# A change to a kernel

A Trainium2 kernel in raw Bass. Each change is traced through the code before it is run; then its result is given, and at the end why.

## The inputs

The reference program's inputs, by name, type and shape:

~~~text
L0_attn_x: float32 [4, 512, 128]
L0_attn_W_state: float32 [128, 128]
L0_attn_b_state: float32 [128]
L0_attn_W_gate: float32 [128, 128]
L0_attn_b_gate: float32 [128]
L0_ffn_ln1_w: float32 [128]
L0_ffn_ln1_b: float32 [128]
L0_ffn_in_proj_w: float32 [384, 128]
L0_ffn_in_proj_b: float32 [384]
L0_ffn_out_proj_w: float32 [128, 128]
L0_ffn_out_proj_b: float32 [128]
L0_ffn_ln2_w: float32 [128]
L0_ffn_ln2_b: float32 [128]
L0_ffn_router_w: float32 [8, 128]
L0_ffn_w1: float32 [8, 128, 256]
L0_ffn_w2: float32 [8, 256, 128]
L1_attn_w_qkv: float32 [128, 3072]
L1_attn_b_qkv: float32 [3072]
L1_attn_w_out: float32 [1024, 128]
L1_attn_b_out: float32 [128]
L1_ffn_Wp1: float32 [128, 128]
L1_ffn_bp1: float32 [128]
L1_ffn_Wp2: float32 [128, 8]
L1_ffn_bp2: float32 [8]
L1_ffn_W1: float32 [8, 128, 256]
L1_ffn_b1: float32 [8, 256]
L1_ffn_W2: float32 [8, 256, 128]
L1_ffn_b2: float32 [8, 128]
L1_ffn_Wo: float32 [128, 128]
L1_ffn_bo: float32 [128]
~~~

## The kernel

This version passes the check below. Parts that the changes do not touch are left out, as marked.

~~~python
from contextlib import ExitStack
import numpy as np
import concourse.bass as bass
from concourse import mybir
ALU = mybir.AluOpType
ACT = mybir.ActivationFunctionType
F32 = mybir.dt.float32
F32R = mybir.dt.float32r
I32 = mybir.dt.int32
X = mybir.AxisListType.X
P = 128
B, T, D = 4, 512, 128
CH = T // P
BD = B * D
H0, HD0 = 16, 8
E = 8
F = 256
FT = F // P
H1, HD1 = 16, 64
PAIRS = H1 // 2
UNIT = 256
UNITS = B * T // UNIT
TB = P // H1
KB = UNIT // TB
MB = KB // 4
VECTOR_SPREADS = (4, 6)
OB = MB // 2
EPS = 1e-5
NEG = -3.0e38
MASKED = -1.0e30
XNT_STEP = (0, 19, 28, 37)
PX_STEP = (0, 27, 35, 46)
ATT_EXP_STEP = (53, 69, 88, 105)
ATTT_STEP = (98, 120, 143, 168)
H2T_STEP = (134, 151, 174, 194)
ROUTER_EXP_STEP = 204
MOE_STEP = 207
MOE_PERIOD = 9
GATE_TANH_STEP = [MOE_STEP + MOE_PERIOD * c + 1 for c in range(CH)]
MOE_LAG = 20
FREE_US = 0.3
COPY_BANKS = 2
COPIES = ([(kind, c) for c in range(CH) for kind in ("xnT", "px")]
          + [("attT", 0), ("attT", 1), ("h2T", 0), ("attT", 2), ("h2T", 1), ("attT", 3), ("h2T", 2), ("h2T", 3)])
COPY_AT = {use: n for n, use in enumerate(COPIES)}
MISC_BANKS = 4
MISC = ([("bias", 0, 0)] + [("qkv", 0, b) for b in range(B)] + [("qkv", 1, b) for b in range(B)]
# ... lines 48 to 50 left out
MISC_AT = {use: n for n, use in enumerate(MISC)}
def build(nc, ins, out):
    with ExitStack() as ctx:
        def sb(name, *shape, dt=F32):
            return ctx.enter_context(nc.sbuf_tensor(name, list(shape), dt))
        def sem(name):
            return ctx.enter_context(nc.semaphore(name))
        bank = [ctx.enter_context(nc.psum_tensor(f"bank{i}", [P, 512], F32)) for i in range(8)]
        first = ExitStack()
        def first_sb(name, *shape):
            return first.enter_context(nc.sbuf_tensor(name, list(shape), F32))
# ... lines 62 to 94 left out
        def over(tensor, shape, first=0):
            flat = tensor[:]
            while len(flat.shape) > 2:
                free = "abcd"[:len(flat.shape) - 1]
                flat = flat.rearrange(f"p {' '.join(free)} -> p {' '.join(free[:-2])} ({free[-2]} {free[-1]})")
            names = "abcd"[:len(shape)]
            flat = flat[:, first:first + int(np.prod(shape))]
            return flat.rearrange(f"p ({' '.join(names)}) -> p {' '.join(names)}", **dict(zip(names, shape)))
# ... lines 103 to 137 left out
        xn2_tok = over(xnT, (CH, B, D))
        xn2T = sb("xn2T", P, UNITS + 1, UNIT)
        a1 = sb("a1", P, B)
        rt = sb("rt", 1, 6, B, E)
# ... lines 142 to 190 left out
        xn2T_done = sem("xn2T_written")
        halved = sem("w_out_halved")
        bc_done = sem("scaled_biases_ready")
        p1_ready = sem("policy_hidden_ready")
# ... lines 195 to 201 left out
        o_ready = sem("ffn1_out_ready")
        z1_ready = sem("ffn1_sum_ready")
        tz1_ready = sem("ffn1_tanh_ready")
        mix1_ready = sem("ffn1_gate_ready")
# ... lines 206 to 208 left out
        xc = sb("xc", P, UNIT)
        posb = sb("posb", P, PAIRS, P)
        vt = over(xn_tok, (2, H1 * HD1))
        vb = over(w2, (KB, HD1))
        sc1 = over(heads_words, (KB, H1), CH * B * 3 * D + UNIT * H1)
        m1 = over(heads_words, (3, KB), CH * B * 3 * D + UNIT * H1 + KB * H1)
        pex = over(w1, (4, 4, P)).rearrange("p r k (t g) -> p r k t g", t=TB)
        ptT = over(heads_words, (2, 4, P))
        onT = over(z_tok, (UNIT, PAIRS))
        v_dram = nc.dram_tensor("v_by_token", (2, P, H1 * HD1), F32, kind="Internal").ap()
        S, TR, O, PR = bank[0:2], bank[2:4], [bank[4], bank[7]], bank[5:7]
        FB = [bank[2], bank[3], bank[4], bank[7]]
        YB = bank[0:4]
        QB = [bank[5], bank[4], bank[5], bank[4]]
        KB4 = [bank[6], bank[7], bank[6], bank[5]]
        VB = [bank[0], bank[1], bank[6], bank[5]]
        w_split = sem("w_qkv_split")
        halves_ready = sem("unit_split")
        empty_unit = sem("empty_unit_ready")
        masks_in = sem("masks_loaded")
        xc_ready = sem("unit_staged")
        posb_ready = sem("positions_ready")
        q_ready = sem("q_projected")
        q_free = sem("q_copied")
        k_ready = sem("k_projected")
        k_free = sem("k_copied")
        v_ready = sem("v_projected")
        v_free = sem("v_copied")
# ... lines 237 to 258 left out
        def tile_of(t, n):
            return t[:].rearrange("p c b d -> p (c b) d")[:, bass.ds(n, 1), :].rearrange("p a d -> p (a d)")
        def wait_spread(engine, u, m):
            if m in VECTOR_SPREADS:
                engine.wait_ge(spread_v, len(VECTOR_SPREADS) * u + VECTOR_SPREADS.index(m) + 1)
            else:
                others = [n for n in range(MB) if n not in VECTOR_SPREADS]
                engine.wait_ge(spread_p, len(others) * u + others.index(m) + 1)
        def copy_of(n, half, h):
            src = O[n % 2][half * HD1:(half + 1) * HD1, :].rearrange("p (k t q h) -> p k t q h", k=4, t=TB, h=2)
            dst = onT[h * HD1:(h + 1) * HD1, n * 64:(n + 1) * 64, :].rearrange("p (k j t) q -> p k j (t q)", k=4, j=2)
            return dst[:, :, half, :], src[:, :, :, :, h].rearrange("p k t q -> p k (t q)")
        block = ctx.enter_context(nc.Block())
        def misc_bank(use):
            return bank[3 + MISC_AT[use] % MISC_BANKS]
        def turn_bank(c):
            return bank[7] if c < CH - 1 else bank[1]
        def copy_bank(use):
            return bank[1 + COPY_AT[use] % COPY_BANKS]
        @block.sync
        def _(sp):
# ... lines 280 to 303 left out
            def v_store():
                sp.dma_start(v_dram.rearrange("b p n -> p b n"), vt[:]).then_inc(v_out, 16)
            def v_load():
                sp.dma_start(vb[:], v_dram.rearrange("b (k t) (g d) -> (t g) (b k) d", t=TB, d=HD1)
                             ).then_inc(v_in, 16)
            def y_store(u):
                sp.dma_start(out[bass.ds(u, 1), :, :, :].rearrange("u b p d -> p (u b) d"),
                             s_all[:].rearrange("p c b d -> p (c b) d")[:, bass.ds(2 * u, 2), :]).then_inc(d_out, 16)
# ... lines 312 to 323 left out
            with sp.Fori(0, UNITS - 1) as u:
# ... lines 325 to 335 left out
                y_store(u)
            sp.wait_ge(v_in, 16 * UNITS)
            sp.wait_ge(xc_ready, 16 * (UNITS + 1))
            sp.wait_ge(y_done, 2 * UNITS)
            y_store(UNITS - 1)
            sp.wait_ge(d_out, 16 * UNITS)
        N_EARLY, N_MOE, N_LATE = 7 * 16, 2 * 16, 12 * 16
        @block.gpsimd
        def _(gp):
# ... lines 345 to 354 left out
            def own(ins_):
                steps[0] += 1
                ins_.then_inc(pool, 1)
                gp.wait_ge(pool, steps[0])
            def deviation(ln, c):
                gp.wait_ge(var_ready, ln * CH + c + 1)
                nc.gpsimd.tensor_tensor(rstd[:, ln, c, :], var[:, ln, c, :], exps[:], ALU.pow).then_inc(rstd_ready, 1)
            def second_norm(c):
                gp.wait_ge(rstd_ready, c + 1)
                own(nc.gpsimd.tensor_tensor(again[:, c, :], mv[:, 0, c, :, 1], rstd[:, 0, c, :], ALU.mult))
                own(nc.gpsimd.tensor_tensor(again[:, c, :], again[:, c, :], rstd[:, 0, c, :], ALU.mult))
                own(nc.gpsimd.tensor_scalar(again[:, c, :], again[:, c, :], EPS, None, ALU.add))
                nc.gpsimd.tensor_tensor(again[:, c, :], again[:, c, :], exps[:], ALU.pow).then_inc(again_ready, 1)
# ... lines 368 to 377 left out
            def qk_products(c):
                gp.wait_ge(misc_free, MISC_AT[("qkv", c, B - 1)] + 1)
                n = 0
                for s in range(B):
                    q = qkv[:, c, s:s + 1, 0:D].broadcast_to([P, s + 1, D])
                    ins_ = nc.gpsimd.tensor_tensor(prod[:, c, n:n + s + 1, :], q, qkv[:, c, 0:s + 1, D:2 * D], ALU.mult)
                    n += s + 1
                ins_.then_inc(qk_prod, 1)
            def pv_products(c):
                gp.wait_ge(prob_ready, c + 1)
                n = 0
                for s in range(B):
                    for u in range(s + 1):
                        prb = sc[:, c, s, u, :].unsqueeze(2).broadcast_to([P, H0, HD0])
                        dst = att[:, c, 0, :] if s == 0 else prod[:, c, n, :]
                        ins_ = nc.gpsimd.tensor_tensor(
                            dst.rearrange("p (h d) -> p h d", h=H0), prb,
                            qkv[:, c, u, 2 * D:3 * D].rearrange("p (h d) -> p h d", h=H0), ALU.mult)
                        n += 1
                ins_.then_inc(pv_prod, 1)
            def plus_bias(c):
                gp.wait_ge(normed, c + 1)
                nc.gpsimd.tensor_tensor(
                    xnb[:, c], xn_tok[:, c], rows0[:, 3 * D:4 * D].unsqueeze(1).broadcast_to([P, B, D]),
                    ALU.add).then_inc(xnb_ready, 1)
# ... lines 403 to 421 left out
            def positions_of(chunk):
                nc.gpsimd.tensor_tensor(posb[:], chunk.broadcast_to([P, PAIRS, P]),
                                        bqk[:, 1, :].unsqueeze(2).broadcast_to([P, PAIRS, P]),
                                        ALU.add).then_inc(posb_ready, 1)
            positions_of(pos[:, 0:1, :])
            nc.gpsimd.memset(xn2T[:, UNITS, :], 0.0).then_inc(empty_unit, 1)
            for c in range(CH):
                deviation(2, c)
# ... lines 430 to 435 left out
            def spread_pool(u, m):
                gp.wait_ge(turned, u * MB + m + 1)
                nc.gpsimd.tensor_tensor(
                    pex[:, m % 4], sc1[:, 4 * m:4 * m + 4, :].unsqueeze(2).broadcast_to([P, 4, TB, H1]),
                    own_token[:].unsqueeze(1).unsqueeze(3).broadcast_to([P, 4, TB, H1]), ALU.mult).then_inc(spread_p, 1)
            def output(u, b):
                s = tile_of(s_all, 2 * u + b)
                gp.wait_ge(s_free, 2 * u + b + 3)
                nc.gpsimd.tensor_tensor(s, s, tile_of(z1, 2 * u + b), ALU.mult).then_inc(gated, 1)
                gp.wait_ge(gated, 2 * u + b + 1)
                nc.gpsimd.tensor_tensor(s, s, tile_of(x_tok, 2 * u + b), ALU.add).then_inc(y_done, 1)
            gp.wait_ge(k_free, 4)
            positions_of(pos[:, 1:2, :])
            with gp.Fori(0, UNITS - 1) as u:
                gp.wait_ge(prob, u + 1)
                for m in range(4):
                    spread_pool(u, m)
                gp.wait_ge(k_free, 4 * u + 8)
                positions_of(pos[:, bass.ds(u + 2, 1), :])
                spread_pool(u, 5)
                spread_pool(u, 7)
                output(u, 0)
                output(u, 1)
            gp.wait_ge(prob, UNITS)
            for m in range(MB):
                if m not in VECTOR_SPREADS:
# ... lines 462 to 465 left out
        def _(pe):
            def fill(use):
                n = MISC_AT[use]
                if n >= MISC_BANKS:
                    pe.wait_ge(misc_free, n - MISC_BANKS + 1)
                return misc_bank(use)
            def turn(dst, src):
                for b in range(B):
                    mm = pe.transpose(dst[:, b * P:(b + 1) * P], src[:, b, :], ident[:])
                return mm
            def fill_copy(use):
                n = COPY_AT[use]
                if n >= COPY_BANKS:
                    pe.wait_ge(copied, n - COPY_BANKS + 1)
                return copy_bank(use)
            def turn_xn(c):
                pe.wait_ge(normed, c + 1)
                turn(fill_copy(("xnT", c)), xn_tok[:, c]).then_inc(copy_ready, 1)
            def proj_px(c):
                dst = fill_copy(("px", c))
                pe.wait_ge(copied, COPY_AT[("xnT", c)] + 1)
                pe.matmul(dst[:], w_state[:], xnT[:, c].rearrange("p b t -> p (b t)"),
                          start=True, stop=True).then_inc(copy_ready, 1)
            def per_token(use, lhs, rhs, n):
                dst = fill(use)
                for b in range(B):
                    mm = pe.matmul(dst[:, b * n:(b + 1) * n], lhs[:, b, :], rhs, start=(b == 0), stop=(b == B - 1),
                                   skip_group_check=True)
                mm.then_inc(misc_ready, 1)
            def heads(c):
                for b in range(B):
                    pe.matmul(fill(("qkv", c, b))[:, 0:3 * D], xnT[:, c, b, :], w_in[:],
                              start=True, stop=True).then_inc(misc_ready, 1)
            def turn_att(c):
                pe.wait_ge(att_ready, c + 1)
                turn(fill_copy(("attT", c)), att[:, c]).then_inc(copy_ready, 1)
            def gate(c):
                per_token(("gate", c, 0), xnT[:, c], w_gate[:], D)
            def proj(c):
                pe.wait_ge(copied, COPY_AT[("attT", c)] + 1)
                per_token(("proj", c, 0), attT[:, c], w_op[:], D)
            def turn_h2(c):
                pe.wait_ge(normed, CH + c + 1)
                turn(fill_copy(("h2T", c)), z_tok[:, c]).then_inc(copy_ready, 1)
            def router(c):
                pe.wait_ge(copied, COPY_AT[("h2T", c)] + 1)
                per_token(("router", c, 0), h2T[:, c], w_router[:], E)
# ... lines 513 to 547 left out
            def hidden(i):
                c, e = divmod(i, E)
                for f in range(FT):
                    n = FT * i + f
                    if n < 4:
                        pe.wait_ge(misc_free, len(MISC))
                        pe.wait_ge(copied, len(COPIES))
                    else:
                        pe.wait_ge(hg_ready, n - 3)
                    pe.matmul(bank[1 + n % 4][:], w1[:, (e * F + f * P):(e * F + (f + 1) * P)],
                              h2T[:, c].rearrange("p b t -> p (b t)"), start=True, stop=True).then_inc(hm_ready, 1)
            def mix_out(i):
                e = i % E
                pe.wait_ge(hg_ready, FT * (i + 1))
                if i >= 2:
                    pe.wait_ge(y_free, i - 1)
                for f in range(FT):
                    for b in range(B):
                        mm = pe.matmul(bank[5 + i % 2][:, b * D:(b + 1) * D],
                                       hg[:, (FT * i + f) % 4, b * P:(b + 1) * P], w2[:, e, f, :],
                                       start=(f == 0 and b == 0), stop=(f == FT - 1), skip_group_check=True)
                mm.then_inc(y_ready, 1)
            def turn_state(c):
                pe.wait_ge(chain_state, (c + 1) * P)
                if c:
                    pe.wait_ge(xn2T_done, c)
                turn(turn_bank(c), state[:, c]).then_inc(sT_ready, 1)
            def turn_xn2(c):
                pe.wait_ge(normed, 2 * CH + c + 1)
                pe.wait_ge(sT_free, c + 1)
                turn(turn_bank(c), xn2_tok[:, c]).then_inc(xn2T_ready, 1)
            pe.wait_ge(d_moe, N_MOE)
            hidden(0)
            for i in range(CH * E):
                if i + 1 < CH * E:
                    hidden(i + 1)
                mix_out(i)
                if i >= 2 * E and i % E == 2:
                    turn_xn2(i // E - 2)
                if i >= E and i % E == 3:
                    turn_state(i // E - 1)
            turn_xn2(CH - 2)
            def w_parts(part, cols):
                return w_hi[:, part, cols], w_lo[:, part, cols]
            def product(dst, left, right, start, stop):
                pairs = [(left[0], right[0]), (left[0], right[1]), (left[1], right[0])]
                for n, (lhs, rhs) in enumerate(pairs):
                    mm = pe.matmul(dst, lhs, rhs, start=start and n == 0, stop=stop and n == 2, skip_group_check=True)
                return mm
            def project_heads(u, part, quads, whole=False):
                ready, free = ((q_ready, q_free), (k_ready, k_free))[part]
                for quad in quads:
                    if quad == 3 and part:
                        pe.wait_ge(q_free, 4 * u + 3)
                    elif quad >= 2:
                        pe.wait_ge(free, 4 * u + quad - 1)
                    elif quad == 0 and not whole:
                        if part == 0:
                            pe.wait_ge(halves_ready, u)
                        pe.wait_ge(s_free, 2 * (u - 1) + part + 1)
                    for j in range(2):
                        col = (2 * quad + j) * P
                        dst = (QB, KB4)[part][quad][:, j * UNIT:(j + 1) * UNIT]
                        if whole:
                            mm = pe.matmul(dst, w_qkv[:, part, col:col + P], xc[:],
                                           start=(j == 0), stop=(j == 1), skip_group_check=True)
                        else:
                            mm = product(dst, w_parts(part, slice(col, col + P)), (xc_hi[:], xc_lo[:]), j == 0, j == 1)
                    mm.then_inc(ready, 1)
            def project_v(u, n, whole=False):
                b, half = divmod(n, 2)
                if b:
                    pe.wait_ge(k_free, 4 * u + 3 + half)
                elif not whole:
                    pe.wait_ge(z1_ready, B)
                    pe.wait_ge(sc_max, u * MB)
                cols, tokens = slice(half * 512, (half + 1) * 512), slice(b * P, (b + 1) * P)
                if whole:
                    mm = pe.matmul(VB[n][:], xc[:, tokens], w_qkv[:, 2, cols], start=True, stop=True)
                else:
                    mm = product(VB[n][:], (xc_hi[:, tokens], xc_lo[:, tokens]), w_parts(2, cols), True, True)
                mm.then_inc(v_ready, 1)
            def scores(u, m, first=False):
                if not first or m >= 2:
                    pe.wait_ge(sc_max, u * MB + m - 1)
                for i in range(4):
                    cols = slice((4 * m + i) * TB, (4 * m + i + 1) * TB)
                    mm = pe.matmul(S[m % 2][:, i * P:(i + 1) * P], qT[:, cols, :].rearrange("p t h -> p (t h)"),
                                   kT[:, cols, :].rearrange("p t h -> p (t h)"),
                                   start=(i == 0), stop=(i == 3), skip_group_check=True)
                mm.then_inc(score, 1)
            def turn_probs(u, m):
                wait_spread(pe, u, m)
                pe.wait_ge(tcopy, u * MB + m + 1)
                for i in range(4):
                    mm = pe.transpose(TR[m % 2][:, i * P:(i + 1) * P],
                                      pex[:, m % 4, i].rearrange("p t g -> p (t g)"), ident[:])
                mm.then_inc(turned, 1)
            def values(u, last=False):
                for m in range(MB):
                    if m and m + 1 < MB:
                        turn_probs(u, m + 1)
                    if m == MB - 1:
                        attention_out(u, 0, last)
                    if m == 0:
                        pe.wait_ge(v_in, u * 16 + 16)
                    pe.wait_ge(tcopy, u * MB + m + 3)
                    if m % 2 == 0:
                        pe.wait_ge(even_copied, u * OB + m // 2 + 1)
                        pe.wait_ge(odd_copied, u * OB + m // 2 + 1)
                    if not last and m == 0:
                        pe.wait_ge(q_free, 4 * u + 8)
                    if not last and m == 2:
                        pe.wait_ge(k_free, 4 * u + 6)
                    for i in range(4):
                        half, col = i % 2, 2 * (m % 2) + i // 2
                        mm = pe.matmul(O[m // 2 % 2][half * HD1:(half + 1) * HD1, col * P:(col + 1) * P],
                                       vb[:, 4 * m + i, :], ptT[:, m % 2, i], start=(col == 0), stop=(col == 3),
                                       skip_group_check=True)
                    mm.then_inc(pvd, 1)
                    if not last and m in (1, 3):
                        project_v(u + 1, 2 + m // 2)
            def attention_out(u, b, last=False):
                pe.wait_ge(even_copied, u * OB + 2 * b + 4)
                pe.wait_ge(odd_copied, u * OB + 2 * b + 4)
                if last:
                    pe.wait_ge(s_free, 2 * u + b + 1)
                else:
                    pe.wait_ge(v_free, 4 * u + 8 - b)
                for p in range(PAIRS):
                    mm = pe.matmul(PR[b][:, 0:D], onT[:, b * P:(b + 1) * P, p], w_out[:, p, :],
                                   start=(p == 0), stop=(p == PAIRS - 1))
                mm.then_inc(s_ready, 1)
            pe.wait_ge(d_late, N_LATE)
            pe.wait_ge(y_free, CH * E)
            turn_state(CH - 1)
            pe.wait_ge(xc_ready, 16)
            project_heads(0, 0, (0, 1), whole=True)
            project_heads(0, 1, (0, 1), whole=True)
            turn_xn2(CH - 1)
            project_heads(0, 0, (2,), whole=True)
            project_heads(0, 1, (2,), whole=True)
            project_heads(0, 0, (3,), whole=True)
            project_heads(0, 1, (3,), whole=True)
            pe.wait_ge(xn2T_done, CH)
            xn2T_cb = xn2T[:, 0:UNITS, :].rearrange("p u t -> p (u t)").rearrange("p (c b t) -> p c b t", c=CH, b=B)
            pe.matmul(bank[2][:, 0:B], w_p1[:], xn2T_cb[:, CH - 1, :, P - 1], start=True, stop=True).then_inc(p1_ready, 1)
            project_v(0, 0, whole=True)
            project_v(0, 1, whole=True)
            pe.wait_ge(a1_ready, 1)
            for b in range(B):
                mm = pe.matmul(bank[3][0:1, b * E:(b + 1) * E], a1[:, b:b + 1], w_p2[:],
                               start=(b == 0), stop=(b == B - 1), skip_group_check=True)
            mm.then_inc(p2_ready, 1)
            project_v(0, 2, whole=True)
            project_v(0, 3, whole=True)
            pe.wait_ge(masks_in, 32)
            pe.wait_ge(q_free, 4)
            pe.wait_ge(v_free, 2)
            for m in range(MB):
# ... lines 708 to 717 left out
            for b in range(B):
# ... lines 719 to 723 left out
                for f in range(FT):
                    mm = pe.matmul(bank[5 + b % 2][:], ew[:, b, F + f * D:F + (f + 1) * D], hg1[:, b, f, :],
                                   start=(f == 0), stop=(f == FT - 1))
                mm.then_inc(r_ready, 1)
            pe.wait_ge(sc_max, MB)
            for b in range(B):
                pe.wait_ge(r_done, b + 1)
                for t in range(CH):
                    mm = pe.matmul(YB[b][:, t * D:(t + 1) * D], rT[:, b, t * P:(t + 1) * P], w_o[:],
                                   start=(t == 0), stop=(t == CH - 1), skip_group_check=True)
                mm.then_inc(o_ready, 1)
            pe.wait_ge(halved, 2)
            pe.wait_ge(w_split, 6)
            pe.sem_inc(turned, 4)
            pe.sem_inc(pvd, 2)
            pe.sem_inc(s_ready, 2)
            with pe.Fori(0, UNITS - 1) as u:
                project_heads(u + 1, 0, (0, 1))
                project_heads(u + 1, 1, (0, 1))
                project_heads(u + 1, 0, (2,))
                project_heads(u + 1, 1, (2,))
                project_heads(u + 1, 0, (3,))
                project_v(u + 1, 0)
                project_v(u + 1, 1)
                turn_probs(u, 0)
                project_heads(u + 1, 1, (3,))
                turn_probs(u, 1)
                values(u)
                for m in range(MB):
                    scores(u + 1, m)
                    if m == 1:
                        attention_out(u, 1)
            turn_probs(UNITS - 1, 0)
            turn_probs(UNITS - 1, 1)
            values(UNITS - 1, last=True)
            attention_out(UNITS - 1, 1, last=True)
        @block.scalar
        def _(act):
            def halves(t):
                return t.rearrange("p b t -> p (b t)")
            def copy_half(use, h, dst, bias=None, scale=1.0):
                c = use[1]
                if h == 0:
                    act.wait_ge(copy_ready, COPY_AT[use] + 1)
                cols = slice(h * 256, (h + 1) * 256)
                o, i = halves(dst[:, c])[:, cols], copy_bank(use)[:, cols]
                ins_ = (nc.scalar.copy(o, i) if bias is None else
                        nc.scalar.activation(o, i, ACT.Identity, bias=bias, scale=scale))
                if h:
                    ins_.then_inc(copied, 1)
            def side(t):
                for c in range(CH):
                    for h in range(2):
                        if c and t == XNT_STEP[c] + h:
                            copy_half(("xnT", c), h, xnT)
                        if c and t == PX_STEP[c] + h:
                            copy_half(("px", c), h, px, cols0[:, 0:1])
                        if t == ATTT_STEP[c] + h:
# ... lines 782 to 804 left out
                i, r = divmod(t - MOE_STEP, MOE_PERIOD)
                if 0 <= i < CH * E and r in (0, 2, 4, 6):
                    n, h = FT * i + r // 4, r // 2 % 2
                    if h == 0:
# ... lines 809 to 811 left out
                    cols = slice(h * 256, (h + 1) * 256)
                    o = nc.scalar.activation(hg[:, n % 4, cols], bank[1 + n % 4][:, cols], ACT.Gelu)
                    if h:
                        o.then_inc(hg_ready, 1)
# ... lines 816 to 822 left out
            for t in range(T):
                act.wait_ge(chain_sum, t + 1)
                nc.scalar.activation(state[:, t // P, :, t % P], bank[0][:, 0:B], ACT.Tanh).then_inc(chain_state, 1)
                side(t)
            for t in range(T, MOE_STEP + MOE_PERIOD * E * CH + MOE_LAG + 3):
                side(t)
            def q_copy(u, quads):
                for quad in quads:
                    act.wait_ge(q_ready, 4 * u + quad + 1)
                    for j in range(2):
                        for h in range(2):
                            pair = 2 * quad + j
                            rows = slice(h * HD1, (h + 1) * HD1)
                            q = nc.scalar.activation(qT[0:HD1, :, 2 * pair + h], QB[quad][rows, j * UNIT:(j + 1) * UNIT],
                                                     ACT.Identity, bias=bq8[rows, pair:pair + 1],
                                                     scale=float(HD1) ** -0.5)
                    q.then_inc(q_free, 1)
            def even_copy(u, n):
                act.wait_ge(pvd, u * MB + 2 * n + 4)
                if n % 2 == 0:
                    act.wait_ge(s_ready, 2 * u + n // 2 + 1)
                for h in range(2):
                    dst, src = copy_of(n, 0, h)
                    o = nc.scalar.copy(dst, src)
                o.then_inc(even_copied, 1)
            def values(u):
                for m in range(MB):
                    act.wait_ge(turned, u * MB + m + 5)
                    act.wait_ge(pvd, u * MB + m + 1)
                    nc.scalar.copy(ptT[:, m % 2].rearrange("p k c -> p (k c)"), TR[m % 2][:]).then_inc(tcopy, 1)
                    if m >= 2 and m % 2 == 0:
                        even_copy(u, m // 2 - 1)
                even_copy(u, OB - 1)
            act.wait_ge(bc_done, 2)
            q_copy(0, range(4))
            act.wait_ge(p1_ready, 1)
            nc.scalar.activation(a1[:], bank[2][:, 0:B], ACT.Gelu, bias=b_p1[:]).then_inc(a1_ready, 1)
            for b in range(B):
                act.wait_ge(d_exp[b], 16)
# ... lines 862 to 866 left out
            for b in range(B):
                act.wait_ge(z1_ready, b + 1)
                nc.scalar.activation(tz1[:, :, b], z1[:, :, b], ACT.Tanh, scale=0.5).then_inc(tz1_ready, 1)
            act.sem_inc(tcopy, 2)
            act.sem_inc(even_copied, 2)
            with act.Fori(0, UNITS - 1) as u:
# ... lines 873 to 876 left out
                values(u)
            act.wait_ge(sc_sub, UNITS)
            nc.scalar.activation(sc1[:], sc1[:], ACT.Exp).then_inc(sc_exp, 1)
            values(UNITS - 1)
        @block.vector
        def _(dve):
            count = [0]
            def own(ins_):
                count[0] += 1
                ins_.then_inc(vec, 1)
                return count[0]
            def stats_of(ln, c, src, b):
                own(nc.vector.bn_stats(stats[:, ln, c, b, :], src[:, c, b, :]))
            def aggr_of(ln, c, b, done):
                dve.wait_ge(vec, done)
                return own(nc.vector.bn_aggr(mv[:, ln, c, b, :], stats[:, ln, c, b, :]))
            def variance(ln, c, done):
                dve.wait_ge(vec, done)
                nc.vector.tensor_scalar(var[:, ln, c, :], mv[:, ln, c, :, 1], EPS, None, ALU.add).then_inc(var_ready, 1)
            def read(use):
                dve.wait_ge(misc_ready, MISC_AT[use] + 1)
                return misc_bank(use)
            def flat(t):
                return t.rearrange("p b t -> p (b t)")
            def ln_stats(ln, c, src):
                for b in range(B):
                    stats_of(ln, c, src, b)
                    yield 0.2
                base = count[0] - B
                for b in range(B):
                    last = aggr_of(ln, c, b, base + b + 1)
                    if b % 2:
                        yield 0.15
                variance(ln, c, last)
                yield 0.07
            def norm(ln, c, src, dst):
                dve.wait_ge(rstd_ready, ln * CH + c + 1)
                for b in range(B):
                    ins_ = nc.vector.tensor_scalar(dst[:, c, b, :], src[:, c, b, :], mv[:, ln, c, b, 0:1],
                                                   rstd[:, ln, c, b:b + 1], ALU.subtract, ALU.mult)
                    if b == B - 1:
                        ins_.then_inc(normed, 1)
                        if ln == 0 and c:
                            assert slot[0] < XNT_STEP[c], (c, slot)
                    yield 0.2
# ... lines 922 to 928 left out
            def until(t):
                while slot[0] < t:
                    yield None
# ... lines 932 to 962 left out
            def pause(steps):
                yield from until(slot[0] + steps)
            def evac_xn2T(c):
                dve.wait_ge(xn2T_ready, c + 1)
                for h in range(2):
                    ins_ = nc.vector.tensor_copy(xn2T[:, 2 * c + h, :], turn_bank(c)[:, h * UNIT:(h + 1) * UNIT])
                    if h:
                        ins_.then_inc(xn2T_done, 1)
                    yield 0.34
            def heads(c):
                dve.wait_ge(again_ready, c + 1)
                for b in range(B):
                    nc.vector.scalar_tensor_tensor(out=qkv[:, c, b, :], in0=read(("qkv", c, b))[:, 0:3 * D],
                                                   scalar=again[:, c, b:b + 1], in1=rows0[:, 0:3 * D],
                                                   op0=ALU.mult, op1=ALU.add).then_inc(misc_free, 1)
                    yield 0.47
            def att_scores(c):
                dve.wait_ge(qk_prod, c + 1)
                n = 0
                for s in range(B):
# ... lines 983 to 986 left out
                    yield 0.13 * s + 0.2
                dve.wait_ge(vec, last)
                last = own(nc.vector.tensor_reduce(mx0[:, c], sc[:, c].rearrange("p s u h -> p s h u"), X, ALU.max))
                yield 0.34
                dve.wait_ge(vec, last)
                nc.vector.tensor_tensor(sc[:, c], sc[:, c], mx0[:, c].unsqueeze(2).broadcast_to([P, B, B, H0]),
                                        ALU.subtract).then_inc(sc_ready, 1)
                assert slot[0] <= ATT_EXP_STEP[c], (c, slot)
                yield 0.34
            def att_probs(c):
                yield from until(ATT_EXP_STEP[c] + 1)
                dve.wait_ge(pe_ready, c + 1)
                last = own(nc.vector.tensor_reduce(rs0[:, c], sc[:, c].rearrange("p s u h -> p s h u"), X, ALU.add))
                yield 0.34
                dve.wait_ge(vec, last)
                last = own(nc.vector.reciprocal(rs0[:, c], rs0[:, c]))
                yield 0.47
                dve.wait_ge(vec, last)
                nc.vector.tensor_tensor(sc[:, c], sc[:, c], rs0[:, c].unsqueeze(2).broadcast_to([P, B, B, H0]),
                                        ALU.mult).then_inc(prob_ready, 1)
                yield 0.34
            def att_values(c):
                dve.wait_ge(pv_prod, c + 1)
                n = 1
                for s in range(1, B):
                    ins_ = nc.vector.tensor_reduce(att[:, c, s, :], prod[:, c, n:n + s + 1, :].rearrange("p u e -> p e u"),
                                                   X, ALU.add)
                    n += s + 1
                    if s < B - 1:
                        yield 0.2 + 0.13 * s
                ins_.then_inc(att_ready, 1)
                assert slot[0] < ATTT_STEP[c], (c, slot)
                yield 0.6
            def gate_sum(c):
                for h in range(2):
                    i = slice(2 * h, 2 * h + 2)
                    ins_ = nc.vector.tensor_tensor(
                        tg[:, c, i], read(("gate", c, 0))[:, h * 256:(h + 1) * 256].rearrange("p (b d) -> p b d", b=2),
                        rows0[:, 4 * D:5 * D].unsqueeze(1).broadcast_to([P, 2, D]), ALU.add)
                    if h:
                        ins_.then_inc(misc_free, 1)
                        assert slot[0] < GATE_TANH_STEP[c], (c, slot)
                    yield 0.34
            def attention_sum(c):
                dve.wait_ge(xnb_ready, c + 1)
                for h in range(2):
                    i = slice(2 * h, 2 * h + 2)
                    ins_ = nc.vector.tensor_tensor(flat(x1[:, c, i]), read(("proj", c, 0))[:, h * 256:(h + 1) * 256],
                                                   flat(xnb[:, c, i]), ALU.add)
                    if h:
                        ins_.then_inc(misc_free, 1)
                    yield 0.34
                dve.wait_ge(misc_free, MISC_AT[("proj", c, 0)] + 1)
                yield from ln_stats(1, c, x1)
            def second(c):
                yield from norm(1, c, x1, z_tok)
                assert slot[0] < H2T_STEP[c], (c, slot)
            def logits(c):
                ins_ = nc.vector.tensor_copy(lg[:, c * B:(c + 1) * B, :],
                                             read(("router", c, 0))[:, 0:B * E].rearrange("p (b e) -> p b e", b=B))
                ins_.then_inc(misc_free, 1)
                yield 0.1
            def side():
# ... lines 1050 to 1102 left out
                def wide(v):
                    return v.unsqueeze(2).broadcast_to([P, CH * B, E])
# ... lines 1105 to 1111 left out
                def first_max(src, top, n, hot):
                    m = own(nc.vector.tensor_tensor(hot[:], src[:], wide(top), ALU.is_equal))
                    dve.wait_ge(vec, m)
                    m = own(nc.vector.tensor_tensor(hot[:], hot[:], fall, ALU.mult))
                    yield 0.2
                    dve.wait_ge(vec, m)
                    m = own(nc.vector.tensor_reduce(r16[:, n], hot[:], X, ALU.max))
                    dve.wait_ge(vec, m)
                    own(nc.vector.tensor_tensor(hot[:], hot[:], wide(r16[:, n]), ALU.is_equal))
                    yield 0.2
# ... lines 1122 to 1143 left out
                def constants():
                    dve.wait_ge(d_late, N_LATE)
                    nc.vector.tensor_scalar(rows1[:, D:2 * D], rows1[:, D:2 * D], 0.3, None, ALU.mult).then_inc(bc_done, 1)
                    yield 0.2
                    nc.vector.tensor_scalar(bq8[:], bqk[:, 0, :], float(HD1) ** -0.5, None, ALU.mult).then_inc(bc_done, 1)
                    yield 0.2
                spare = constants()
                dve.wait_ge(vec, count[0])
                last = [None] * B
                for i in range(CH * E):
                    c, e = divmod(i, E)
                    yield from until(MOE_STEP + MOE_PERIOD * i + MOE_LAG)
                    dve.wait_ge(y_ready, i + 1)
                    for b in range(B):
                        if e:
                            dve.wait_ge(vec, last[b])
                        ins_ = nc.vector.scalar_tensor_tensor(
                            out=x1[:, c, b, :], in0=bank[5 + i % 2][:, b * D:(b + 1) * D],
                            scalar=gates[:, c * B + b, e:e + 1], in1=x1[:, c, b, :], op0=ALU.mult, op1=ALU.add)
                        last[b] = own(ins_)
                        if b < B - 1:
                            yield 0.27
                    dve.wait_ge(vec, last[B - 1])
                    dve.sem_inc(y_free, 1)
                    if e == E - 1:
                        dve.sem_inc(z_ready, 1)
                    yield 0.27
                    if c and e == 2:
                        spare = prep(c - 1)
                    for _ in range(4):
                        yield next(spare, 0.0) or 0.1
                    if c and e == 7:
                        yield from spare
                    if c >= 2 and e == 1:
                        yield from evac_xn2T(c - 2)
            work = side()
            budget = 0.0
            for t in range(T):
# ... lines 1182 to 1185 left out
                else:
                    dve.wait_ge(chain_state, t)
                    prev = state[:, (t - 1) // P, :, (t - 1) % P]
                if t and t % P == 0:
                    dve.wait_ge(copied, COPY_AT[("px", t // P)] + 1)
                nc.vector.tensor_tensor(bank[0][:, 0:B], px[:, t // P, :, t % P], prev, ALU.add).then_inc(chain_sum, 1)
                slot[0] = t
                budget = min(budget + FREE_US, FREE_US)
                while budget > 0.12:
                    spent = next(work, None)
                    if spent is None:
                        break
                    budget -= spent
            slot[0] = 10 ** 6
            for _ in work:
                pass
            def k_copy(u, quad):
                dve.wait_ge(k_ready, 4 * u + quad + 1)
                if quad == 0:
                    dve.wait_ge(posb_ready, u + 1)
                for h in range(2):
                    rows = slice(h * HD1, (h + 1) * HD1)
                    pairs = slice(2 * quad, 2 * quad + 2)
                    for b in range(2):
                        k = nc.vector.tensor_tensor(
                            kT[0:HD1, b * P:(b + 1) * P, 4 * quad + h:4 * quad + h + 3:2].rearrange("p t j -> p j t"),
                            KB4[quad][rows, :].rearrange("p (j b t) -> p j b t", j=2, b=2)[:, :, b, :],
                            posb[rows, pairs, :], ALU.add)
                k.then_inc(k_free, 1)
            def v_copy(u, n):
                b, half = divmod(n, 2)
                cols = slice(half * 512, (half + 1) * 512)
                dve.wait_ge(v_ready, 4 * u + n + 1)
                nc.vector.tensor_tensor(vt[:, b, cols], VB[n][:], bv_row[:, cols], ALU.add).then_inc(v_free, 1)
            def per_block(t):
                return t.unsqueeze(2).broadcast_to([P, KB, H1])
            def block_scores(u, m):
                dve.wait_ge(score, u * MB + m + 1)
                nc.vector.tensor_reduce(sc1[:, 4 * m:4 * m + 4, :],
                                        S[m % 2][:].rearrange("p (k t g) -> p k g t", k=4, t=TB), X, ALU.max
                                        ).then_inc(sc_max, 1)
            def centre(u):
                dve.wait_ge(sc_max, u * MB + MB)
                nc.vector.tensor_reduce(m1[:, 0], sc1[:], X, ALU.max).then_inc(small, 1)
                dve.wait_ge(small, u * 3 + 1)
                nc.vector.tensor_tensor(sc1[:], sc1[:], per_block(m1[:, 0]), ALU.subtract).then_inc(sc_sub, 1)
            def probs(u):
                dve.wait_ge(sc_exp, u + 1)
                nc.vector.tensor_reduce(m1[:, 1], sc1[:], X, ALU.add).then_inc(small, 1)
                dve.wait_ge(small, u * 3 + 2)
                nc.vector.reciprocal(m1[:, 2], m1[:, 1]).then_inc(small, 1)
                dve.wait_ge(small, u * 3 + 3)
                nc.vector.tensor_tensor(sc1[:], sc1[:], per_block(m1[:, 2]), ALU.mult).then_inc(prob, 1)
            def spread_vector(u, m):
                if m == VECTOR_SPREADS[0]:
                    dve.wait_ge(prob, u + 1)
                dve.wait_ge(turned, u * MB + m + 1)
                nc.vector.tensor_tensor(
                    pex[:, m % 4], sc1[:, 4 * m:4 * m + 4, :].unsqueeze(2).broadcast_to([P, 4, TB, H1]),
                    own_token[:].unsqueeze(1).unsqueeze(3).broadcast_to([P, 4, TB, H1]), ALU.mult).then_inc(spread_v, 1)
            def odd_copy(u, n):
                dve.wait_ge(pvd, u * MB + 2 * n + 4)
                if n % 2 == 0:
                    dve.wait_ge(s_ready, 2 * u + n // 2 + 1)
                for h in range(2):
                    dst, src = copy_of(n, 1, h)
                    o = nc.vector.tensor_copy(dst, src)
                o.then_inc(odd_copied, 1)
            def output(u, b):
                dve.wait_ge(s_ready, 2 * u + b + 3)
                nc.vector.tensor_tensor(tile_of(s_all, 2 * u + b), PR[b][:, 0:D], rows1[:, 0:D],
                                        ALU.add).then_inc(s_free, 1)
            for _ in evac_xn2T(CH - 2):
                pass
            for _ in prep(CH - 1):
                pass
            k_copy(0, 0)
            k_copy(0, 1)
            for _ in evac_xn2T(CH - 1):
                pass
            k_copy(0, 2)
            k_copy(0, 3)
            v_copy(0, 0)
            v_copy(0, 1)
            dve.wait_ge(p2_ready, 1)
            lgs, eq = rt[:, 0], rt[:, 1]
            m = own(nc.vector.tensor_tensor(lgs, bank[3][0:1, 0:B * E].rearrange("p (b e) -> p b e", b=B),
                                            b_p2[:].unsqueeze(1).broadcast_to([1, B, E]), ALU.add))
            dve.wait_ge(vec, m)
# ... lines 1275 to 1288 left out
            def split_unit(n):
                dve.wait_ge(xc_ready, n * 16 + 32)
                nc.vector.tensor_copy(xc_hi[:], xc[:]).then_inc(small_split, 1)
                dve.wait_ge(small_split, n + 1)
                nc.vector.tensor_tensor(xc_lo[:], xc[:], xc_hi[:].bitcast(F32), ALU.subtract).then_inc(halves_ready, 1)
            dve.wait_ge(v_ready, 4)
            dve.wait_ge(xnb2_ready, CH)
            for n in range(6):
                part, cols = n // 2, slice(n % 2 * 512, (n % 2 + 1) * 512)
                m = own(nc.vector.tensor_copy(w_hi[:, part, cols], w_qkv[:, part, cols]))
                dve.wait_ge(vec, m)
                nc.vector.tensor_tensor(w_lo[:, part, cols], w_qkv[:, part, cols], w_hi[:, part, cols].bitcast(F32),
                                        ALU.subtract).then_inc(w_split, 1)
            split_unit(0)
            for b in range(B):
                dve.wait_ge(d_exp[b], 16)
                dve.wait_ge(r_ready, b + 1)
                nc.vector.tensor_scalar(rT[:, b, :], bank[5 + b % 2][:], ew[:, b, 2 * F + 2:2 * F + 3], None,
                                        ALU.add).then_inc(r_done, 1)
            dve.sem_inc(s_free, 2)
            dve.wait_ge(xnb2_ready, CH)
            for b in range(B):
                dve.wait_ge(o_ready, b + 1)
                nc.vector.scalar_tensor_tensor(out=z1[:, :, b, :], in0=YB[b][:].rearrange("p (c d) -> p c d", c=CH),
                                               scalar=0.3, in1=xnb2[:, :, b, :], op0=ALU.mult, op1=ALU.add).then_inc(z1_ready, 1)
            for b in range(B):
                dve.wait_ge(tz1_ready, b + 1)
                nc.vector.scalar_tensor_tensor(out=z1[:, :, b], in0=tz1[:, :, b], scalar=1.0, in1=z1[:, :, b],
                                               op0=ALU.add, op1=ALU.mult)
            dve.wait_ge(halved, 2)
            dve.sem_inc(odd_copied, 2)
            def unit(u, last=False):
                if last:
                    probs(u)
                else:
                    k_copy(u + 1, 0)
                    probs(u)
                    k_copy(u + 1, 1)
                    k_copy(u + 1, 2)
                    k_copy(u + 1, 3)
                    dve.wait_ge(v_out, u * 16 + 16)
                    v_copy(u + 1, 0)
                    v_copy(u + 1, 1)
                for n in range(OB):
                    if n < len(VECTOR_SPREADS):
                        spread_vector(u, VECTOR_SPREADS[n])
                    odd_copy(u, n)
                    if not last and n < 2:
                        v_copy(u + 1, 2 + n)
                output(u, 0)
                if last:
                    output(u, 1)
                    return
# ... lines 1342 to 1349 left out
                centre(u + 1)
            with dve.Fori(0, UNITS - 1) as u:
                unit(u)
            unit(UNITS - 1, last=True)
def positions():
    p = np.arange(T, dtype=np.float32)[:, None]
    div = np.exp(np.arange(0, HD1, 2, dtype=np.float32) * np.float32(-(np.log(10000.0) / HD1))).astype(np.float32)
    ang = (p * div).astype(np.float32)
    pe = np.zeros((T, HD1), np.float32)
    pe[:, 0::2] = np.sin(ang)
    pe[:, 1::2] = np.cos(ang)
    both = np.concatenate([pe.T, pe.T], 0).reshape(P, CH, P)
    return np.concatenate([both.repeat(2, 1), both[:, :1]], 1)
def block_masks():
    own = np.zeros((HD1, TB, H1), np.float32)
    own[np.arange(TB), np.arange(TB)] = 1.0
    others = np.zeros_like(own)
    others[:TB] = np.where(own[:TB] == 1.0, 0.0, MASKED)
    return own.reshape(HD1, P), others.reshape(HD1, P)
def kernel(**inputs):
# ... lines 1370 to 1372 left out
    def rows(*vs):
        return np.broadcast_to(np.concatenate(vs)[None, :], (P, sum(v.size for v in vs)))
# ... lines 1375 to 1400 left out
    }
    nc = bacc.Bacc("TRN2", target_bir_lowering=False, num_devices=1)
    arrays, ins = {}, {}
    for name, v in data.items():
        v = np.ascontiguousarray(v)
        arrays[f"in_{name}"] = v
        ins[name] = nc.dram_tensor(f"in_{name}", v.shape, mybir.dt.from_np(v.dtype), kind="ExternalInput").ap()
    out = nc.dram_tensor("out_x", (UNITS, 2, P, D), F32, kind="ExternalOutput").ap()
# ... lines 1409 to 1412 left out
~~~

## The check

Each version is built for the chip and then run in the instruction-level simulator with its race detector on. The run must end, and the outputs must be finite and agree with the reference within bounds. A version can fail by a data race, a semaphore race, a deadlock, NaN or inf, wrong values, a read of memory that it has not written, or a refusal by the build. The simulator fills memory that was never written with NaN and refuses most reads of bytes that still belong to an earlier tile.

## Change 1, to the kernel above

~~~diff
--- before.py
+++ after.py
@@ -218,9 +218,9 @@
         v_dram = nc.dram_tensor("v_by_token", (2, P, H1 * HD1), F32, kind="Internal").ap()
         S, TR, O, PR = bank[0:2], bank[2:4], [bank[4], bank[7]], bank[5:7]
         FB = [bank[2], bank[3], bank[4], bank[7]]
-        YB = bank[0:4]
-        QB = [bank[5], bank[4], bank[5], bank[4]]
-        KB4 = [bank[6], bank[7], bank[6], bank[5]]
+        YB = [bank[0], bank[1], bank[3], bank[4]]
+        QB = [bank[5], bank[2], bank[4], bank[5]]
+        KB4 = [bank[6], bank[7], bank[6], bank[7]]
         VB = [bank[0], bank[1], bank[6], bank[5]]
         w_split = sem("w_qkv_split")
         halves_ready = sem("unit_split")
@@ -595,12 +595,14 @@
                     mm = pe.matmul(dst, lhs, rhs, start=start and n == 0, stop=stop and n == 2, skip_group_check=True)
                 return mm
             def project_heads(u, part, quads, whole=False):
-                ready, free = ((q_ready, q_free), (k_ready, k_free))[part]
+                ready = (q_ready, k_ready)[part]
                 for quad in quads:
-                    if quad == 3 and part:
-                        pe.wait_ge(q_free, 4 * u + 3)
-                    elif quad >= 2:
-                        pe.wait_ge(free, 4 * u + quad - 1)
+                    if quad >= 2 and part:
+                        pe.wait_ge(k_free, 4 * u + quad - 1)
+                    elif quad == 3:
+                        pe.wait_ge(q_free, 4 * u + 1)
+                    elif quad == 2 and not whole:
+                        pe.wait_ge(z1_ready, B)
                     elif quad == 0 and not whole:
                         if part == 0:
                             pe.wait_ge(halves_ready, u)
@@ -616,8 +618,10 @@
                     mm.then_inc(ready, 1)
             def project_v(u, n, whole=False):
                 b, half = divmod(n, 2)
-                if b:
-                    pe.wait_ge(k_free, 4 * u + 3 + half)
+                if n == 2:
+                    pe.wait_ge(k_free, 4 * u + 3)
+                elif n == 3:
+                    pe.wait_ge(q_free, 4 * u + 4)
                 elif not whole:
                     pe.wait_ge(z1_ready, B)
                     pe.wait_ge(sc_max, u * MB)
@@ -636,8 +640,10 @@
                                    kT[:, cols, :].rearrange("p t h -> p (t h)"),
                                    start=(i == 0), stop=(i == 3), skip_group_check=True)
                 mm.then_inc(score, 1)
-            def turn_probs(u, m):
+            def turn_probs(u, m, last=False):
                 wait_spread(pe, u, m)
+                if m == 0 and not last:
+                    pe.wait_ge(q_free, 4 * u + 6)
                 pe.wait_ge(tcopy, u * MB + m + 1)
                 for i in range(4):
                     mm = pe.transpose(TR[m % 2][:, i * P:(i + 1) * P],
@@ -658,7 +664,7 @@
                     if not last and m == 0:
                         pe.wait_ge(q_free, 4 * u + 8)
                     if not last and m == 2:
-                        pe.wait_ge(k_free, 4 * u + 6)
+                        pe.wait_ge(k_free, 4 * u + 8)
                     for i in range(4):
                         half, col = i % 2, 2 * (m % 2) + i // 2
                         mm = pe.matmul(O[m // 2 % 2][half * HD1:(half + 1) * HD1, col * P:(col + 1) * P],
@@ -690,6 +696,7 @@
             project_heads(0, 0, (3,), whole=True)
             project_heads(0, 1, (3,), whole=True)
             pe.wait_ge(xn2T_done, CH)
+            pe.wait_ge(q_free, 2)
             xn2T_cb = xn2T[:, 0:UNITS, :].rearrange("p u t -> p (u t)").rearrange("p (c b t) -> p c b t", c=CH, b=B)
             pe.matmul(bank[2][:, 0:B], w_p1[:], xn2T_cb[:, CH - 1, :, P - 1], start=True, stop=True).then_inc(p1_ready, 1)
             project_v(0, 0, whole=True)
@@ -740,11 +747,10 @@
             with pe.Fori(0, UNITS - 1) as u:
                 project_heads(u + 1, 0, (0, 1))
                 project_heads(u + 1, 1, (0, 1))
-                project_heads(u + 1, 0, (2,))
-                project_heads(u + 1, 1, (2,))
-                project_heads(u + 1, 0, (3,))
+                project_heads(u + 1, 0, (2, 3))
                 project_v(u + 1, 0)
                 project_v(u + 1, 1)
+                project_heads(u + 1, 1, (2,))
                 turn_probs(u, 0)
                 project_heads(u + 1, 1, (3,))
                 turn_probs(u, 1)
@@ -753,8 +759,8 @@
                     scores(u + 1, m)
                     if m == 1:
                         attention_out(u, 1)
-            turn_probs(UNITS - 1, 0)
-            turn_probs(UNITS - 1, 1)
+            turn_probs(UNITS - 1, 0, last=True)
+            turn_probs(UNITS - 1, 1, last=True)
             values(UNITS - 1, last=True)
             attention_out(UNITS - 1, 1, last=True)
         @block.scalar
@@ -1199,11 +1205,11 @@
             slot[0] = 10 ** 6
             for _ in work:
                 pass
-            def k_copy(u, quad):
+            def k_copy(u, quad, halves=(0, 1)):
                 dve.wait_ge(k_ready, 4 * u + quad + 1)
                 if quad == 0:
                     dve.wait_ge(posb_ready, u + 1)
-                for h in range(2):
+                for h in halves:
                     rows = slice(h * HD1, (h + 1) * HD1)
                     pairs = slice(2 * quad, 2 * quad + 2)
                     for b in range(2):
@@ -1211,7 +1217,8 @@
                             kT[0:HD1, b * P:(b + 1) * P, 4 * quad + h:4 * quad + h + 3:2].rearrange("p t j -> p j t"),
                             KB4[quad][rows, :].rearrange("p (j b t) -> p j b t", j=2, b=2)[:, :, b, :],
                             posb[rows, pairs, :], ALU.add)
-                k.then_inc(k_free, 1)
+                if halves[-1] == 1:
+                    k.then_inc(k_free, 1)
             def v_copy(u, n):
                 b, half = divmod(n, 2)
                 cols = slice(half * 512, (half + 1) * 512)
@@ -1321,8 +1328,9 @@
                 if last:
                     probs(u)
                 else:
-                    k_copy(u + 1, 0)
+                    k_copy(u + 1, 0, (0,))
                     probs(u)
+                    k_copy(u + 1, 0, (1,))
                     k_copy(u + 1, 1)
                     k_copy(u + 1, 2)
                     k_copy(u + 1, 3)
~~~

### Trace

1. Diff in order.
 - Banks: `YB` becomes 0,1,3,4; `QB` 5,2,4,5; `KB4` 6,7,6,7. `VB` stays 0,1,6,5, `TR` 2,3, `O` 4,7, `PR` 5,6.
 - `project_heads`: new waits for quads 2 and 3.
 - `project_v`: n=2 waits `k_free` 4u+3; n=3 waits `q_free` 4u+4 instead of `k_free` 4u+4.
 - `turn_probs`: m=0 waits `q_free` 4u+6 unless `last`.
 - `values`: m=2 waits `k_free` 4u+8 instead of 4u+6.
 - Prologue: `q_free` 2 before the bank 2 policy matmul.
 - PE loop order: Q0 Q1 K0 K1 Q2 Q3 V0 V1 K2 T0 K3 T1. Final `turn_probs` calls pass `last=True`.
 - `k_copy` takes `halves`; DVE does half 0 of quad 0, `probs`, then half 1.

2. Prologue banks. Q0 takes bank 5, Q1 bank 2. Is bank 2 still being read by a Gelu? `mix_out(31)` waited `hg_ready` 64, so all hidden banks 1..4 are read. K1 in bank 7 follows `turn_state(3)`, which waited `xn2T_done` 3, so `evac_xn2T(2)` has left bank 7. Q2 in bank 4 needs no wait because of the same 64. K2 in bank 6 waits `k_free` 1. Q3 in bank 5 waits `q_free` 1, which is Q0's copy. K3 in bank 7 waits `k_free` 2, which is K1's copy. All match the occupant.

3. The policy matmul writes bank 2, now Q1's. `pe.wait_ge(q_free, 2)` covers ACT's read. V2 in bank 6 waits `k_free` 3, K2's copy; V3 in bank 5 waits `q_free` 4, Q3's copy.

4. A lost guard: V3 used to wait `k_free` 4 before the first scores read `kT`. Is anything left? The printed waits are `masks_in` 32, `q_free` 4 and `v_free` 2. DVE issues `k_copy(0, 3)` before `v_copy(0, 0)` and `v_copy(0, 1)`, whose `then_inc(v_free, 1)` fires at completion. The Trainium skill's TensorE page gives VectorE a strict FIFO queue, and the VectorE page says that the next op cannot issue until the pipe empties. So an increment from the second later op implies that the `kT` writes finished. This also clears bank 7 of K3's read before `FB[3]` uses it.

5. Expert phase. Lines 708-717 and 719-723, with the `FB` writes and their waits, are left out. Banks 2,3,4,7 are still `FB`. Q's reads of 2 and 4 are closed by `q_free` 4, the policy read of bank 2 by `a1_ready`. `YB[2]`, `YB[3]` are banks 3 and 4, both expert hidden banks. The r products read `hg1[:, b, f, :]` for every b and both f, so they have to follow the Gelus that empty them; the printed lines show no other later user. The exact wait is unseen.

6. First loop trip, u=0, argument u+1=1. Q0 in bank 5: `s_free` ≥ 1, after r reads (`r_done` already awaited by PE). Q1 in bank 2: no wait. `YB` no longer contains bank 2, so there is no pending z1 read there. K0 in bank 6: `s_free` ≥ 2, with `r_done` 4 awaited. K1 in bank 7: not in `YB`. Q2 in bank 4, now `YB[3]`: `pe.wait_ge(z1_ready, B)` orders it after the z1 read. V0, V1 in banks 0,1 also follow that wait, and T1 in bank 3 follows in program order. DVE produces all four z1 increments before its loop, and their own waits are for `o_ready`, issued earlier by PE, and `xnb2_ready`. No cycle.

7. Middle trip, u=3, argument 4. Is bank 2 free when Q1 writes without a wait? `values(2)` at m=7 waited `tcopy` 16+7+3=26, and the copy of m raises it to 8u+m+3, so every `TR` read of unit 2 is complete. Banks 4 and 7: `attention_out(2, 1)` waited both copy semaphores for 8+2+4=14, the value after n=3 (4·2+3+3), so O reads are done. Bank 5: `s_free` ≥ 7, given by `output(2, 0)`. Bank 6: `s_free` ≥ 8, given by `output(2, 1)`.

8. Same trip, reuse within it. Q3 in bank 5 waits `q_free` 17, Q0's copy. K2 in bank 6 waits `k_free` 17, K0's. T0 in bank 2 waits `q_free` 4·3+6=18, Q1's copy. K3 in bank 7 waits `k_free` 18, K1's. O in bank 4 at m=0 waits `q_free` 20, covering Q2. O in bank 7 at m=2 waits `k_free` 20, covering K3; the old 4u+6 would have been too low and was changed. V2 in bank 6 waits 19, K2's. V3 in bank 5 waits `q_free` 20, Q3's. `attention_out(3, 0)` in bank 5 waits `v_free` 20, V3's copy; the one in bank 6 waits 19, V2's.

9. `scores(4, m)` reads `kT`: formerly V3's wait gave `k_free` 4u+8. The m=2 wait in `values` now gives exactly that (20), before any score. `qT` is covered by the m=0 wait.

10. The split `k_copy`. Half 0 has no increment; half 1 carries it and covers half 0 by DVE order. Could K2 overwrite bank 6 between the halves? It waits `k_free` 17, raised only after half 1. `posb` is refilled by Pool only after `k_free` 4u+8. Other callers use the default and keep one increment, so counts stay four per unit. Operands and partitions are unchanged.

11. Deadlock? K2 needs K0's copy, which sits after `probs(u)` on DVE; `probs` needs `sc_exp`. ACT lines 873-876, which place the Exp and the Q copies, are left out. Q0..Q3 are all issued before K2, and Q3 needs only Q0's copy. With all Q copies before `values`, either placement around the Exp proceeds: `sc_sub` came from the earlier `centre`. V0, V1 wait `sc_max` 8(u+1), already reached by `centre`. T0 needs Pool's spread, which needs `prob`; K3 needs K1's copy, which needs no turn. DVE waits for K3 before V copies, and PE reaches K3 after T0, with no DVE work behind K3 required. T1 uses Pool too. No loop appears.

12. Last trips. Loop u=6: T0 waits `q_free` 30, below the total 32. After the loop, u=7 would ask 34, never reached, but `last=True` skips it; bank 2 then holds no Q. `values(7, last=True)` skips both new-range waits, and its inner `turn_probs` start at m=2.

13. `xc_hi`/`xc_lo` refill: the DVE lines 1342-1349 are left out; V3 in `values` remains the last reader, as before, so reordering the earlier projections does not move that end.

14. Every moved bank has a count that matches its previous reader, and both lost `k_free` guards have substitutes. The riskiest access is Q1 in bank 2, shared with the policy product and `TR[0]`; `pe.wait_ge(q_free, 2)` and `pe.wait_ge(q_free, 4 * u + 6)` close it. Remaining doubt lies in the unseen ACT and expert lines. The forecast is a pass.

Verdict before the run: it passes the check (chance of passing: 90 in 100).

### Result

The version passed the check.

## Why change 1 passed

A near version failed with a data race:

~~~text
PsumBankConflict: PSUM bank conflict (core 0): PE WRITE(bank2) and the earlier Activation READ(bank2) both use PSUM bank 2, partitions 0-31, and nothing orders them: the earlier instruction is Activation instruction #701 and engine PE is only synchronized with Activation instructions through #698.
Prior Instruction I-3130 : ACT Activation out=[dt.float32@heads_words_set+6150:[[11264, 64], [16, 256]]] in=[dt.float32@bank2_set+256:[[512, 64], [1, 256]], dt.float32@bq8_set+3:[[8, 64], [1, 1]], 0.125, 0] func=ActivationFunctionType.Identity 
[cut]
~~~

From that version to this one:

~~~diff
--- before.py
+++ after.py
@@ -697,4 +697,5 @@
             project_heads(0, 1, (3,), whole=True)
             pe.wait_ge(xn2T_done, CH)
+            pe.wait_ge(q_free, 2)
             xn2T_cb = xn2T[:, 0:UNITS, :].rearrange("p u t -> p (u t)").rearrange("p (c b t) -> p c b t", c=CH, b=B)
             pe.matmul(bank[2][:, 0:B], w_p1[:], xn2T_cb[:, CH - 1, :, P - 1], start=True, stop=True).then_inc(p1_ready, 1)
~~~

The weak place is bank 2 in the prologue. `QB[1]` is now bank 2, which the policy product `pe.matmul(bank[2][:, 0:B], w_p1[:], ...)` writes soon afterwards. The change also drops Q3's wait to `q_free` 1, Q0's copy. The old Q3 wait was `q_free` 2, and Q1 sat in bank 4. `xn2T_done` says nothing about ACT's Q copies. The added `pe.wait_ge(q_free, 2)` holds the product until Q1's last copy has completed.

The near version differs only by that line. Its message shows ACT reading bank 2 at offset 256 with bias `bq8_set+3`: quad 1, pair 3, first half, the third of Q1's four copies. PE is synchronized only through #698. That is likely Q0's last copy, since #701 minus three is #698, and it matches the wait for 1.

The deciding rule comes from the message and the PSUM page: two engines must be ordered by bank and quadrant, even at different columns (the product takes 0 to 3, the read 256 to 511). By that page an overlap on trn2 raises `PSUM_COLLISION`; not run on a chip.

In the loop, `pe.wait_ge(q_free, 4 * u + 6)` orders Q1's reads of bank 2 before `TR[0]` is written.

The trace in hindsight. The forecast was right. Step 3 decided it: `pe.wait_ge(q_free, 2)` "covers ACT's read", exactly the access the near version raced on. The semaphore counts of steps 7, 8, 9 and 12 recount correctly. Step 4 is false where it rests on "the next op cannot issue until the pipe empties": the VectorE page says a next op that is not held starts earlier, and that the DRAIN is no visibility fence. The simulator accepted the prologue order, which settles nothing about the chip. Step 5's expert waits and step 11's Q copy placement rested on left-out lines, step 11 by assuming "all Q copies before `values`"; the pass settles both doubts for the simulator.

To carry over. When PSUM banks are reassigned, list every later writer of each newly shared bank, one-off prologue products included, and check that the wait count reaches the copy of the new occupant; a wait lowered elsewhere may no longer supply it.
